# A change to a kernel

A Trainium2 kernel in raw Bass. Each change is traced through the code before it is run; then its result is given, and at the end why.

## The reference

~~~python
import numpy as np
import jax
import jax.numpy as jnp
def _softmax(x, axis=-1):
    return jax.nn.softmax(x, axis=axis)
def _gelu(x):
    return jax.nn.gelu(x, approximate=True)
def _silu(x):
    return jax.nn.silu(x)
def _sigmoid(x):
    return jax.nn.sigmoid(x)
def _layernorm(x, axis=-1, eps=1e-05):
    m = jnp.mean(x, axis=axis, keepdims=True)
    v = jnp.var(x, axis=axis, keepdims=True)
    return (x - m) / jnp.sqrt(v + eps)
def _scatter_add(tgt, idx, src, axis=0):
    return tgt.at[idx].add(src)
def _segment_sum(src, seg, n):
    return jax.ops.segment_sum(src, seg, n)
kernel_name = 'mk_seq_preln_d1_jaxref_r4_dde111'
def setup_inputs(seed: int=0):
    np.random.seed(seed)
    _w = jnp.asarray
    def _L0_attn_setup():
        import jax, jax.numpy as jnp
        import numpy as np
        B, S, D, H = (2, 512, 256, 16)
        HD = D // H
        key = jax.random.key(seed)
        ks = jax.random.split(key, 16)
        sc = 0.02
        return {'hidden_states': jax.random.normal(ks[0], (B, S, D), jnp.float32), 'Wq': jax.random.normal(ks[1], (D, D), jnp.float32) * sc, 'bq': jnp.zeros((D,), jnp.float32), 'Wk': jax.random.normal(ks[2], (D, D), jnp.float32) * sc, 'bk': jnp.zeros((D,), jnp.float32), 'Wv': jax.random.normal(ks[3], (D, D), jnp.float32) * sc, 'bv': jnp.zeros((D,), jnp.float32), 'Wo': jax.random.normal(ks[4], (D, D), jnp.float32) * sc, 'bo': jnp.zeros((D,), jnp.float32), 'rel_W': jax.random.normal(ks[5], (3, 2 * D), jnp.float32) * sc, 'rel_b': jnp.zeros((3,), jnp.float32), 'logical_bias': jax.random.normal(ks[6], (H, 3), jnp.float32) * sc, 'gate_W': jax.random.normal(ks[7], (H, D), jnp.float32) * sc, 'gate_b': jnp.zeros((H,), jnp.float32)}
    _L0_attn_in = _L0_attn_setup()
    def _L0_ffn_setup():
        import jax, jax.numpy as jnp
        import numpy as np
        D_MODEL, D_FF, N_EXPERTS, TOP_K = (256, 1024, 8, 2)
        key = jax.random.key(seed)
        k0, k1, k2, k3 = jax.random.split(key, 4)
        x = jax.random.normal(k0, (2, 512, D_MODEL), dtype=jnp.float32)
        Wg = jax.random.normal(k1, (D_MODEL, N_EXPERTS), dtype=jnp.float32) * 0.02
        W1 = jax.random.normal(k2, (N_EXPERTS, D_MODEL, D_FF), dtype=jnp.float32) * 0.02
        b1 = jnp.zeros((N_EXPERTS, D_FF), dtype=jnp.float32)
        W2 = jax.random.normal(k3, (N_EXPERTS, D_FF, D_MODEL), dtype=jnp.float32) * 0.02
        b2 = jnp.zeros((N_EXPERTS, D_MODEL), dtype=jnp.float32)
        return {'x': x, 'Wg': Wg, 'W1': W1, 'b1': b1, 'W2': W2, 'b2': b2}
    _L0_ffn_in = _L0_ffn_setup()
    _d = {'L0_attn_hidden_states': _L0_attn_in['hidden_states'], 'L0_attn_Wq': _L0_attn_in['Wq'], 'L0_attn_bq': _L0_attn_in['bq'], 'L0_attn_Wk': _L0_attn_in['Wk'], 'L0_attn_bk': _L0_attn_in['bk'], 'L0_attn_Wv': _L0_attn_in['Wv'], 'L0_attn_bv': _L0_attn_in['bv'], 'L0_attn_Wo': _L0_attn_in['Wo'], 'L0_attn_bo': _L0_attn_in['bo'], 'L0_attn_rel_W': _L0_attn_in['rel_W'], 'L0_attn_rel_b': _L0_attn_in['rel_b'], 'L0_attn_logical_bias': _L0_attn_in['logical_bias'], 'L0_attn_gate_W': _L0_attn_in['gate_W'], 'L0_attn_gate_b': _L0_attn_in['gate_b'], 'L0_ffn_Wg': _L0_ffn_in['Wg'], 'L0_ffn_W1': _L0_ffn_in['W1'], 'L0_ffn_b1': _L0_ffn_in['b1'], 'L0_ffn_W2': _L0_ffn_in['W2'], 'L0_ffn_b2': _L0_ffn_in['b2']}
    _x0 = _d['L0_attn_hidden_states']
    _d['L0_attn_hidden_states'] = jax.random.normal(jax.random.fold_in(jax.random.key(seed), 1), (1, 4096, 256), dtype=_x0.dtype)
    del _x0
    return _d
def reference(L0_attn_hidden_states, L0_attn_Wq, L0_attn_bq, L0_attn_Wk, L0_attn_bk, L0_attn_Wv, L0_attn_bv, L0_attn_Wo, L0_attn_bo, L0_attn_rel_W, L0_attn_rel_b, L0_attn_logical_bias, L0_attn_gate_W, L0_attn_gate_b, L0_ffn_Wg, L0_ffn_W1, L0_ffn_b1, L0_ffn_W2, L0_ffn_b2):
    def _L0_attn_ref(hidden_states, Wq, bq, Wk, bk, Wv, bv, Wo, bo, rel_W, rel_b, logical_bias, gate_W, gate_b):
        import jax, jax.numpy as jnp
        import numpy as np
        B, S, D, H = (2, 512, 256, 16)
        HD = D // H
        x = hidden_states
        b, s, d = x.shape
        h = gate_W.shape[0]
        hd = d // h
        scale = hd ** 0.5
        q = (x @ Wq.T + bq).reshape(b, s, h, hd)
        k = (x @ Wk.T + bk).reshape(b, s, h, hd)
        v = (x @ Wv.T + bv).reshape(b, s, h, hd)
        attn_scores = jnp.einsum('bihd,bjhd->bhij', q, k) / scale
        li = x @ rel_W[:, :d].T
        lj = x @ rel_W[:, d:].T
        logits = li[:, :, None, :] + lj[:, None, :, :] + rel_b
        relation_probs = jax.nn.softmax(logits, axis=-1)
        bias = jnp.einsum('bijk,hk->bhij', relation_probs, logical_bias)
        gate = jax.nn.sigmoid(x @ gate_W.T + gate_b)
        gate = jnp.transpose(gate, (0, 2, 1))[..., None]
        attn_scores = attn_scores + gate * bias
        attn_weights = jax.nn.softmax(attn_scores, axis=-1)
        out = jnp.einsum('bhij,bjhd->bihd', attn_weights, v).reshape(b, s, d)
        return out @ Wo.T + bo
    def _L0_ffn_ref(x, Wg, W1, b1, W2, b2):
        import jax, jax.numpy as jnp
        import numpy as np
        D_MODEL, D_FF, N_EXPERTS, TOP_K = (256, 1024, 8, 2)
        B = x.shape[:-1]
        xs = x.reshape(-1, x.shape[-1])
        T = xs.shape[0]
        gate_logits = xs @ Wg
        weights, sel = jax.lax.top_k(gate_logits, TOP_K)
        weights = jax.nn.softmax(weights.astype(jnp.float32), axis=1).astype(x.dtype)
        h = jax.nn.relu(jnp.einsum('td,edf->etf', xs, W1) + b1[:, None, :])
        out_e = jnp.einsum('etf,efd->etd', h, W2) + b2[:, None, :]
        tok = jnp.arange(T)
        picked = out_e[sel, tok[:, None]]
        out = jnp.einsum('tk,tkd->td', weights, picked)
        return out.reshape(*B, x.shape[-1])
    x = L0_attn_hidden_states
    x = x + _L0_attn_ref(_layernorm(x, axis=-1), L0_attn_Wq, L0_attn_bq, L0_attn_Wk, L0_attn_bk, L0_attn_Wv, L0_attn_bv, L0_attn_Wo, L0_attn_bo, L0_attn_rel_W, L0_attn_rel_b, L0_attn_logical_bias, L0_attn_gate_W, L0_attn_gate_b)
    x = x + _L0_ffn_ref(_layernorm(x, axis=-1), L0_ffn_Wg, L0_ffn_W1, L0_ffn_b1, L0_ffn_W2, L0_ffn_b2)
    return x
_drawn_inputs = setup_inputs
def setup_inputs(seed=0):
    import zlib
    import numpy as np
    out = dict(_drawn_inputs(seed))
    spreads = {'L0_attn_bq': (0.0, 0.8),
     'L0_attn_bk': (0.0, 2.0),
     'L0_attn_bv': (0.0, 0.1),
     'L0_attn_bo': (0.0, 0.1),
     'L0_attn_rel_b': (0.0, 2.0),
     'L0_attn_gate_b': (0.0, 2.0),
     'L0_ffn_b1': (0.0, 0.286),
     'L0_ffn_b2': (0.0, 0.1)}
    factors = {'L0_attn_Wq': 8.0,
     'L0_attn_Wk': 8.0,
     'L0_attn_Wv': 8.0,
     'L0_attn_rel_W': 33.634,
     'L0_attn_logical_bias': 31.77,
     'L0_attn_gate_W': 53.621}
    for name, (base, spread) in spreads.items():
        noise = np.random.default_rng([zlib.crc32(name.encode()), seed]).standard_normal(out[name].shape)
        drawn = base * np.exp(spread * noise) if base else spread * noise
        out[name] = jnp.asarray(drawn.astype(out[name].dtype))
    for name, factor in factors.items():
        out[name] = (out[name] * factor).astype(out[name].dtype)
    return out
~~~

## The kernel

This version passes the check below. Parts that the changes do not touch are left out, as marked.

~~~python
from contextlib import ExitStack
import concourse.bass as bass
from concourse import mybir
F32 = mybir.dt.float32
F16 = mybir.dt.float16
U32 = mybir.dt.uint32
I32 = mybir.dt.int32
ALU = mybir.AluOpType
ACT = mybir.ActivationFunctionType
AX = mybir.AxisListType
P = 128
S, D, H, HD = 4096, 256, 16, 16
NT = S // P
KC = D // P
PAIRS = H // 2
HH = H // 2
NB, BI = 8, 16
IS = P // 2
JU = 512
UNITS = S // JU
SPU = 2 * JU // P
STEPS = 2 * NT
VW = HD + 1
VPAD = H * VW + 15
E, F, TOP = 8, 1024, 2
FT = F // P
TB = 512
BT = TB // P
NBLK = (TOP * S - E) // TB + E
PAD = NT // 2
GT = 4
GROUPS = NT // GT
EPS = 1e-5
EXP_MAX = 43.0
ROWS = 6 * BI
MX_FIRST, MX_LAST = 2, 57
MXU = S // 512
MXN = H * MXU
def mx_units(m):
    m = min(max(m - MX_FIRST, 0), MX_LAST - MX_FIRST)
    return m * MXN // (MX_LAST - MX_FIRST)
def in_chunks(eng, chunk):
    with eng.Fori(0, (NT - 2) // 2) as pair:
        chunk(pair * 2, 0, pair + 1, False)
        chunk(pair * 2 + 1, 1, pair + 1, False)
    chunk(NT - 2, 0, NT // 2, False)
    chunk(NT - 1, 1, NT // 2, True)
def bank_owner(jobs, n, ring=8):
# ... lines 49 to 51 left out
    return eng, sum(1 for e in jobs[:n - ring + 1] if e == eng)
def identity_into(nc, pool, t, zeroed, made):
    nc.gpsimd.memset(t, 0.0).then_inc(zeroed, 1)
    pool.wait_ge(zeroed, 1)
    nc.gpsimd.affine_select(out=t, in_=t, compare_op=ALU.not_equal, fill=1.0, base=0,
                            pattern=[[-1, P]], channel_multiplier=1).then_inc(made, 1)
def project_inputs(nc, kst, vp, hidden, wqT, bq, wkT, bk, wvT, bv, relT, rel_b, lbT, gwT, gate_b,
                   q_dram, c_dram, const_dram, dj_dram):
    with ExitStack() as ctx:
        def sb(name, shape, dt=F32):
            return ctx.enter_context(nc.sbuf_tensor("a_" + name, shape, dt))
        def sem(name):
            return ctx.enter_context(nc.semaphore("a_" + name))
        ps = ctx.enter_context(nc.psum_tensor("a_ps", [P, 8, 512], F32))
# ... lines 66 to 95 left out
        w_in, zeroed, ident_made, zero_made, ones_made = (sem(n) for n in (
            "w_in", "zeroed", "ident_made", "zero_made", "ones_made"))
# ... lines 98 to 111 left out
        N_W = 14
        block = ctx.enter_context(nc.Block())
        def act_before(n):
            return sum(1 for e in jobs[:n] if e == "act")
        def dve_before(n):
            return sum(1 for e in jobs[:n] if e == "dve")
# ... lines 118 to 171 left out
        def _(pool):
            nc.gpsimd.memset(zero16[:, :], 0.0).then_inc(zero_made, 1)
            identity_into(nc, pool, ident[:, :], zeroed, ident_made)
            nc.gpsimd.memset(vp[:, :, :], 1.0).then_inc(ones_made, 1)
            for i, r in enumerate((32, 96)):
                pool.wait_ge(ones_made, i + 1)
                nc.gpsimd.memset(kst[r:r + 16, :, :], 1.0).then_inc(ones_made, 1)
# ... lines 179 to 181 left out
            def link(ins):
                chain[0] += 1
                ins.then_inc(dve_step, 1)
                dve.wait_ge(dve_step, chain[0])
# ... lines 186 to 268 left out
        def _(act):
            for q in range(4):
                act.wait_ge(var_done, q + 1)
                nc.scalar.activation(std[:, 8 * q:8 * q + 8], rstd[:, 8 * q:8 * q + 8], ACT.Sqrt).then_inc(std_done, 1)
            for n, (kind, j) in enumerate(kinds):
                if n == first_qk:
                    act.wait_ge(dve_job, dve_before(first_qk))
                    nc.scalar.activation(gate[:, :, :], g[:, :, 0:H], ACT.Exp, scale=-1.0).then_inc(ez_done, 1)
                    act.wait_ge(w_in, 16 * N_W)
                    nc.scalar.mul(bqk[:, 0:2], bqk[:, 0:2], HD ** -0.5).then_inc(act_step, 1)
                    act.wait_ge(act_step, 1)
                if jobs[n] != "act":
                    continue
                act.wait_ge(pe_job, n + 1)
                if kind == "T":
                    nc.scalar.copy(xnT[:, j % 2, (j // 2) * 512:(j // 2) * 512 + 512], ps[:, n % 8, :]).then_inc(act_job, 1)
                if kind == "DJ":
                    if j == 0:
                        act.wait_ge(qk_split, 64)
                    if j >= 2:
                        act.wait_ge(dj_out[j % 2], 16 * (j // 2))
                    nc.scalar.copy(qk32[0:3, j % 2, :], ps[0:3, n % 8, :]).then_inc(act_job, 1)
                if kind == "QK":
                    if j >= 2:
                        act.wait_ge(qk_split, 2 * (j - 1))
                    m = j // 8
                    nc.scalar.activation(qk32[:, j % 2, :], ps[:, n % 8, :], ACT.Identity, bias=bqk[:, m:m + 1],
                                         scale=HD ** -0.5 if m < 2 else 1.0).then_inc(act_job, 1)
        @block.tensor
        def _(pe):
            pe.wait_ge(ident_made, 1)
            for n, (kind, j) in enumerate(kinds):
                own = bank_owner(jobs, n)
# ... lines 302 to 335 left out
def attend(nc, kst, vp, dj_dram, q_dram, c_dram, const_dram, r_dram, m_dram, att_dram):
    with ExitStack() as ctx:
        def sb(name, shape, dt=F32):
            return ctx.enter_context(nc.sbuf_tensor("b_" + name, shape, dt))
        def sem(name):
            return ctx.enter_context(nc.semaphore("b_" + name))
        sc = ctx.enter_context(nc.psum_tensor("b_sc", [P, 2, 2, 512], F32))
        mx = ctx.enter_context(nc.psum_tensor("b_mx", [P, 2, 512], F32))
        acc = ctx.enter_context(nc.psum_tensor("b_acc", [P, 4, P], F32))
        tail = ctx.enter_context(nc.psum_tensor("b_tail", [P, 4, P], F32))
        dj = sb("dj", [P, 3, S])
        rst = sb("rst", [ROWS, 2, NB, JU], F16)
        pr = sb("pr", [P, 2, HH * P])
        qm = sb("qm", [P, 2, PAIRS, 2, P], F16)
        cm = sb("cm", [ROWS, 2, 2, NB, HH, BI], F16)
        cval = sb("cval", [ROWS, 2, NB, H], F16)
        eye = sb("eye", [ROWS, BI], F16)
        ident = sb("ident", [P, P])
        const = sb("const", [P, 2, H + 4])
        ex = sb("ex", [P, 2, 2, JU])
        rhi = sb("rhi", [P, 2, JU], F16)
        rlo = sb("rlo", [P, 2, JU], F16)
        mxp = sb("mxp", [P, H, MXU])
# ... lines 359 to 361 left out
        oT = sb("oT", [P, 4, P])
        rl = sb("rl", [P, H])
        att = sb("att", [P, H, HD])
        names = ("zeroed", "ident_made", "eye_made", "dj_in", "q_zeroed", "att_zeroed",
                 "q_in", "m_in", "const_in0", "const_in1", "cval_in0", "cval_in1", "c_made",
                 "scores_ready", "p_ready", "pv_done", "mx_ready", "mx_used", "m_step", "m_neg", "m_turned", "m_parts",
                 "m_out", "d_ready", "e_ready", "sum_ready", "ln_ready", "r_ready", "hi_ready", "lo_ready",
                 "r_out00", "r_out01", "r_out10", "r_out11", "r_in0", "r_in1",
                 "acc_read", "o_turned", "att_step", "att_made", "att_out", "att_free", "sp_waited")
        s = {n: sem(n) for n in names}
        block = ctx.enter_context(nc.Block())
        def r_stored(eng, x, u, k):
            if u >= 0:
                eng.wait_ge(s[f"r_out{k}{u % 2}"], 32 * (UNITS // 2 * x + u // 2 + 1))
            elif not (isinstance(x, int) and x == 0):
                eng.wait_ge(s[f"r_out{k}1"], 32 * (UNITS // 2 * x))
        def waited(sp):
            sp.sem_inc(s["sp_waited"], 1)
        def sp_q(sp, x, par):
            for ab in range(2):
                sp.dma_start(qm[64 * ab:64 * ab + 64, par, :, ab, :],
                             q_dram[bass.ds(x, 1), ab].rearrange("o r q t -> r (o q) t")).then_inc(s["q_in"], 16)
        def sp_consts(sp, x, par):
            sp.dma_start(cval[:, par].rearrange("r b h -> r (b h)"),
                         c_dram[bass.ds(x, 1)].rearrange("o a k (i b) h -> (o a k i) (b h)", b=NB)).then_inc(s[f"cval_in{par}"], 16)
            sp.dma_start(const[:, par], const_dram[bass.ds(x, 1)].rearrange("o p n -> (o p) n")).then_inc(s[f"const_in{par}"], 16)
        def sp_write_r(sp, x, u):
            for k in range(2):
                sp.wait_ge(s["lo_ready"], 16 * x + 2 * u + k + 1)
                waited(sp)
                for part, t in ((0, rhi), (1, rlo)):
                    sp.dma_start(r_dram[bass.ds(x, 1), u, part, k].rearrange("o (i b) j -> b (o i) j", b=NB), t[:, k]).then_inc(
                        s[f"r_out{k}{u % 2}"], 16)
# ... lines 395 to 402 left out
        def sp_m(sp, x, par):
            sp.wait_ge(s["m_parts"], 3 * x + 3)
            waited(sp)
            if not (isinstance(x, int) and x == 0):
                sp.wait_ge(s["m_in"], 32 * x)
            sp.dma_start(m_dram[:, :, :], mparts[:, :, :]).then_inc(s["m_out"], 16)
            sp.wait_ge(s["m_out"], 16 * x + 16)
            for ab in range(2):
                sp.dma_start(qm[64 * ab + 32:64 * ab + 35, par, :, ab, :],
                             m_dram.rearrange("(q ab) s i -> ab s q i", ab=2)[ab]).then_inc(s["m_in"], 16)
        @block.sync
        def _(sp):
            for d in range(3):
                sp.dma_start(dj[:, d, :], dj_dram[d].partition_broadcast(P)).then_inc(s["dj_in"], 16)
            sp.wait_ge(s["q_zeroed"], 1)
            for x in range(2):
                sp_consts(sp, x, x)
            sp_q(sp, 0, 0)
            sp.wait_ge(s["att_zeroed"], 1)
            sp.dma_start(att_dram[0], att[:, :, :].rearrange("p h w -> p (h w)")).then_inc(s["att_out"], 16)
            for u in range(UNITS):
                sp_write_r(sp, 0, u)
            sp_read_r(sp, 0, 0, UNITS // 2)
            sp_m(sp, 0, 0)
            sp_q(sp, 1, 1)
            def chunk(c, par, nth, last):
                more = not last and not (isinstance(c, int) and c + 2 >= NT)
                if more:
                    sp_consts(sp, c + 2, par)
                for u in range(UNITS):
                    if u + 1 < UNITS:
                        if u > 0:
                            sp.wait_ge(s["scores_ready"], STEPS * c + SPU * u)
                        sp_read_r(sp, c, u + 1, UNITS // 2 * (c + 1) + (0 if last else len(range((u + 1) % 2, u, 2))))
                    else:
                        sp.wait_ge(s["att_out"], 16 * c + 16)
                        sp.sem_inc(s["att_free"], 1)
                        if not last:
                            sp.wait_ge(s["scores_ready"], STEPS * c + SPU * u)
                            sp_read_r(sp, c + 1, 0, UNITS // 2 * (c + 2))
                    if not last:
                        if u + 1 == UNITS:
                            sp_m(sp, c + 1, 1 - par)
                        sp_write_r(sp, c + 1, u)
                if more:
                    sp.wait_ge(s["scores_ready"], STEPS * c + STEPS)
                    waited(sp)
                    sp_q(sp, c + 2, par)
                sp.wait_ge(s["att_made"], c + 1)
                waited(sp)
                sp.dma_start(att_dram[bass.ds(c, 1)].rearrange("o p n -> (o p) n"),
                             att[:, :, :].rearrange("p h w -> p (h w)")).then_inc(s["att_out"], 16)
            in_chunks(sp, chunk)
            sp.wait_ge(s["att_out"], 16 * NT + 16)
        def pool_c(pool, x, par, nth):
            pool.wait_ge(s[f"cval_in{par}"], 16 * nth)
            if not (isinstance(x, int) and x < 2):
                pool.wait_ge(s["scores_ready"], STEPS * (x - 1))
            for half in range(2):
                nc.gpsimd.tensor_tensor(cm[:, par, half],
                                        cval[:, par, :, HH * half:HH * half + HH].unsqueeze(3).broadcast_to([ROWS, NB, HH, BI]),
                                        eye[:, :].unsqueeze(1).unsqueeze(1).broadcast_to([ROWS, NB, HH, BI]),
                                        ALU.mult).then_inc(s["c_made"], 1)
        def pool_r(pool, x):
            for u in range(UNITS):
                for k in range(2):
                    g = 16 * x + 2 * u + k
                    pool.wait_ge(s["e_ready"], 2 * g + 2)
                    nc.gpsimd.tensor_tensor(ex[:, k, 0], ex[:, k, 0], ex[:, k, 1], ALU.add).then_inc(s["sum_ready"], 1)
                    pool.wait_ge(s["hi_ready"], g + 1)
                    nc.gpsimd.tensor_tensor(rlo[:, k], ex[:, k, 0], rhi[:, k], ALU.subtract).then_inc(s["lo_ready"], 1)
        @block.gpsimd
        def _(pool):
            identity_into(nc, pool, ident[:, :], s["zeroed"], s["ident_made"])
            nc.gpsimd.memset(qm[:, :, :, :, :], 0.0).then_inc(s["q_zeroed"], 1)
            nc.gpsimd.memset(att[:, :, :], 0.0).then_inc(s["att_zeroed"], 1)
            nc.gpsimd.memset(eye[:, :], 0.0).then_inc(s["eye_made"], 1)
            for n in range(ROWS // BI):
                pool.wait_ge(s["eye_made"], n + 1)
                nc.gpsimd.affine_select(out=eye[:, :], in_=eye[:, :], compare_op=ALU.not_equal, fill=1.0,
                                        base=-BI * n, pattern=[[-1, BI]], channel_multiplier=1).then_inc(s["eye_made"], 1)
            pool.wait_ge(s["eye_made"], ROWS // BI + 1)
            pool_c(pool, 0, 0, 1)
            pool_r(pool, 0)
            pool_c(pool, 1, 1, 1)
            def chunk(c, par, nth, last):
                if not last:
                    pool_r(pool, c + 1)
                if not last and not (isinstance(c, int) and c + 2 >= NT):
                    pool_c(pool, c + 2, par, nth + 1)
            in_chunks(pool, chunk)
        def act_r_exp(act, x, u, k):
            act.wait_ge(s["d_ready"], 2 * (16 * x + 2 * u + k) + 2)
            for n, sign in enumerate(((1.0, 1.0), (-1.0, 1.0))[k]):
                nc.scalar.activation(ex[:, k, n], ex[:, k, n], ACT.Exp, scale=sign).then_inc(s["e_ready"], 1)
        def act_r_inv(act, x, u, k):
            g = 16 * x + 2 * u + k
            act.wait_ge(s["sum_ready"], g + 1)
            nc.scalar.activation(ex[:, k, 0], ex[:, k, 0], ACT.Ln, bias=1.0).then_inc(s["ln_ready"], 1)
            act.wait_ge(s["ln_ready"], g + 1)
            nc.scalar.activation(ex[:, k, 0], ex[:, k, 0], ACT.Exp, scale=-1.0).then_inc(s["r_ready"], 1)
        @block.scalar
        def _(act):
            nc.scalar.preload_act_table_set("natural_log_exp_and_others")
            for u in range(UNITS):
                for k in range(2):
                    act_r_exp(act, 0, u, k)
                    act_r_inv(act, 0, u, k)
            def chunk(c, par, nth, last):
                for m in range(STEPS):
                    act.wait_ge(s["scores_ready"], STEPS * c + m + 1)
                    if m >= 2:
                        act.wait_ge(s["pv_done"], STEPS * c + m - 1)
                    nc.scalar.activation(pr[:, m % 2, :], sc[:, m % 2].rearrange("p a b -> p (a b)"),
                                         ACT.Exp).then_inc(s["p_ready"], 1)
                    if not last:
                        u, k, at = m // SPU, m % SPU // 4, m % 4
                        if at == 1:
                            act_r_exp(act, c + 1, u, k)
                        if at == 2:
                            act_r_inv(act, c + 1, u, k)
            in_chunks(act, chunk)
        def dve_max(dve, x, n):
            dve.wait_ge(s["mx_ready"], MXN * x + n + 1)
            nc.vector.tensor_reduce(mxp[:, n // MXU, n % MXU:n % MXU + 1], mx[:, n % 2, :], AX.X, ALU.max).then_inc(s["mx_used"], 1)
        def dve_r_diff(dve, x, par, nth, u, k):
            g = 16 * x + 2 * u + k
            if u == 0 and k == 0:
                dve.wait_ge(s[f"const_in{par}"], 16 * nth)
            if not (isinstance(g, int) and g < 2):
                dve.wait_ge(s["lo_ready"], g - 1)
            cols = slice(u * JU, u * JU + JU)
            for n, (d, b, limit, op) in enumerate((((0, 0, EXP_MAX, ALU.min), (1, 1, EXP_MAX, ALU.min)),
                                                   ((0, 0, -EXP_MAX, ALU.max), (2, 3, EXP_MAX, ALU.min)))[k]):
                nc.vector.tensor_scalar(ex[:, k, n], dj[:, d, cols], const[:, par, b:b + 1], limit, ALU.add,
                                        op).then_inc(s["d_ready"], 1)
        def dve_r_hi(dve, x, u, k):
            g = 16 * x + 2 * u + k
            dve.wait_ge(s["r_ready"], g + 1)
            r_stored(dve, x, u - 1, k)
            nc.vector.tensor_copy(rhi[:, k], ex[:, k, 0]).then_inc(s["hi_ready"], 1)
        def dve_m(dve, x, par):
            dve.wait_ge(s["mx_used"], MXN * x + MXN)
            nc.vector.tensor_reduce(mrow[:, :], mxp[:, :, :], AX.X, ALU.max).then_inc(s["m_step"], 1)
            dve.wait_ge(s["m_step"], 4 * x + 1)
            nc.vector.scalar_tensor_tensor(out=mrow[:, :], in0=mrow[:, :], scalar=-1.0, in1=const[:, par, 4:4 + H],
                                           op0=ALU.mult, op1=ALU.subtract).then_inc(s["m_neg"], 1)
            dve.wait_ge(s["m_turned"], x + 1)
            nc.vector.tensor_copy(mT[:, :], tail[0:H, 0, :]).then_inc(s["m_step"], 1)
            dve.wait_ge(s["m_step"], 4 * x + 2)
            if not (isinstance(x, int) and x == 0):
                dve.wait_ge(s["m_out"], 16 * x)
            nc.vector.tensor_copy(mparts[:, 0], mT[:, :]).then_inc(s["m_parts"], 1)
            dve.wait_ge(s["m_parts"], 3 * x + 1)
            nc.vector.tensor_tensor(mT[:, :], mT[:, :], mparts[:, 0], ALU.subtract).then_inc(s["m_step"], 1)
            dve.wait_ge(s["m_step"], 4 * x + 3)
            nc.vector.tensor_copy(mparts[:, 1], mT[:, :]).then_inc(s["m_parts"], 1)
            dve.wait_ge(s["m_parts"], 3 * x + 2)
            nc.vector.tensor_tensor(mT[:, :], mT[:, :], mparts[:, 1], ALU.subtract).then_inc(s["m_step"], 1)
            dve.wait_ge(s["m_step"], 4 * x + 4)
            nc.vector.tensor_copy(mparts[:, 2], mT[:, :]).then_inc(s["m_parts"], 1)
            dve.wait_ge(s["m_parts"], 3 * x + 3)
        def dve_out(dve, c):
            dve.wait_ge(s["pv_done"], STEPS * c + STEPS)
            nc.vector.tensor_copy(oT[:, :, :], acc[:, :, :]).then_inc(s["acc_read"], 1)
            dve.wait_ge(s["o_turned"], c + 1)
            t = tail[:, :, :].rearrange("p g (c w) -> p (g c) w", w=32)
            nc.vector.reciprocal(rl[:, :], t[:, :, HD]).then_inc(s["att_step"], 1)
            dve.wait_ge(s["att_step"], c + 1)
            dve.wait_ge(s["att_free"], c + 1)
            nc.vector.tensor_tensor(att[:, :, :], t[:, :, 0:HD], rl[:, :].unsqueeze(2).broadcast_to([P, H, HD]),
                                    ALU.mult).then_inc(s["att_made"], 1)
        @block.vector
        def _(dve):
            dve.wait_ge(s["dj_in"], 48)
            for m in range(STEPS):
                u, k, at = m // SPU, m % SPU // 4, m % 4
                if at == 0:
                    dve_r_diff(dve, 0, 0, 1, u, k)
                for n in range(2 * m, 2 * m + 2):
                    dve_max(dve, 0, n)
                if at == 3:
                    dve_r_hi(dve, 0, u, k)
            dve_m(dve, 0, 0)
            def chunk(c, par, nth, last):
                for m in range(STEPS):
                    if last:
                        break
                    u, k, at = m // SPU, m % SPU // 4, m % 4
                    if at == 0:
                        dve_r_diff(dve, c + 1, 1 - par, nth + par, u, k)
                    for n in range(mx_units(m), mx_units(m + 1)):
                        dve_max(dve, c + 1, n)
                    if at == 3:
                        dve_r_hi(dve, c + 1, u, k)
                    if m == MX_LAST:
                        dve_m(dve, c + 1, 1 - par)
                dve_out(dve, c)
            in_chunks(dve, chunk)
        def pe_scores(pe, c, par, m, between=lambda: None):
            jt, half = m // 2, m % 2
            if m == 0:
                pe.wait_ge(s["m_in"], 32 * c + 32)
                pe.wait_ge(s["c_made"], 2 * c + 2)
            if m % SPU == 0:
                u = m // SPU
                pe.wait_ge(s[f"r_in{u % 2}"], 32 * (UNITS // 2 * c + u // 2 + 1))
            if m >= 2:
                pe.wait_ge(s["p_ready"], STEPS * c + m - 1)
            u, j0 = m // SPU, jt % 4 * P
            for p in range(4):
                pair = 4 * half + p
                for side in range(2):
                    pe.matmul(sc[:, half, side, p * P:p * P + P], kst[:, pair, jt * P:jt * P + P],
                              qm[:, par, pair, :, side * IS:side * IS + IS], start=(p == 0), stop=False,
                              skip_group_check=True)
            between()
            for b in range(NB):
                side, i0 = b // (NB // 2), b % (NB // 2) * BI
                out = sc[:, half, side, :].rearrange("p (h i) -> p h i", h=HH)[:, :, i0:i0 + BI]
                ins = pe.matmul(out, rst[:, u % 2, b, j0:j0 + P], cm[:, par, half, b], start=False,
                                stop=(b % (NB // 2) == NB // 2 - 1), skip_group_check=True)
            ins.then_inc(s["scores_ready"], 1)
        def pe_max(pe, x, par, n):
            head, j0 = n // MXU, n % MXU * 512
            if not (isinstance(x, int) and x == 0 and n < 2):
                pe.wait_ge(s["mx_used"], MXN * x + n - 1)
            pe.matmul(mx[:, n % 2, :], qm[:, par, head // 2, head % 2, :], kst[:, head // 2, j0:j0 + 512],
                      start=True, stop=True).then_inc(s["mx_ready"], 1)
        def pe_pv(pe, c, m):
            jt, half = m // 2, m % 2
            pe.wait_ge(s["p_ready"], STEPS * c + m + 1)
            for k in range(HH):
                h = HH * half + k
                ins = pe.matmul(acc[32 * (h % 4):32 * (h % 4) + 32, h // 4, :], vp[:, jt, VW * h:VW * h + 32],
                                pr[:, half].rearrange("p (a h i) -> p h a i", a=2, h=HH)[:, k], start=(m == 0 and k < 4), stop=(jt == NT - 1),
                                skip_group_check=True)
            ins.then_inc(s["pv_done"], 1)
        def pe_m(pe, x):
            pe.wait_ge(s["m_neg"], x + 1)
            pe.transpose(tail[0:H, 0, :], mrow[:, :], ident[:, :]).then_inc(s["m_turned"], 1)
        @block.tensor
        def _(pe):
            pe.wait_ge(s["ident_made"], 1)
            pe.wait_ge(s["q_in"], 32)
            for n in range(MXN):
                pe_max(pe, 0, 0, n)
            pe_m(pe, 0)
            pe_scores(pe, 0, 0, 0)
            pe_scores(pe, 0, 0, 1)
            def chunk(c, par, nth, last):
                for m in range(STEPS):
                    units = [] if last else list(range(mx_units(m), mx_units(m + 1)))
                    def max_unit():
                        if units:
                            if units[0] == 0:
                                pe.wait_ge(s["q_in"], 32 * c + 64)
                            pe_max(pe, c + 1, 1 - par, units.pop(0))
                    if 0 < m < STEPS - 1:
                        pe_scores(pe, c, par, m + 1, max_unit)
                    elif m > 0 and not last:
                        pe_scores(pe, c + 1, 1 - par, 0)
                    max_unit()
                    pe_pv(pe, c, m)
                    max_unit()
                    if m == MX_LAST and not last:
                        pe_m(pe, c + 1)
                if not last:
                    pe_scores(pe, c + 1, 1 - par, 1)
                pe.wait_ge(s["acc_read"], c + 1)
                for g in range(4):
                    ins = pe.transpose(tail[:, g, :], oT[:, g, :], ident[:, :])
                ins.then_inc(s["o_turned"], 1)
            in_chunks(pe, chunk)
def experts(nc, hidden, woT, bo, wg, w1, b1, w2, b2, att_dram, xs_dram, ys_dram, out):
    with ExitStack() as ctx:
        def sb(name, shape, dt=F32):
            return ctx.enter_context(nc.sbuf_tensor("c_" + name, shape, dt))
        def sem(name):
            return ctx.enter_context(nc.semaphore("c_" + name))
        ps = ctx.enter_context(nc.psum_tensor("c_ps", [P, 8, 512], F32))
# ... lines 684 to 718 left out
        slot = sb("slot", [P, NT, E])
# ... lines 720 to 744 left out
        for par in range(2):
# ... lines 746 to 754 left out
        def before(eng, n):
            return sum(1 for e in jobs[:n] if e == eng)
        N_W = 3
# ... lines 758 to 787 left out
        def _(sp):
            for dst, src in ((wo[:, :, :], woT.rearrange("(c p) n -> p c n", p=P)),
                             (wgs[:, :, :], wg.rearrange("(c p) n -> p c n", p=P)),
                             (bob[:, :], bo.partition_broadcast(P))):
                sp.dma_start(dst, src).then_inc(s["w_in"], 16)
            for q in range(4):
                t = slice(8 * q, 8 * q + 8)
                sp.dma_start(a[:, t, :], att_dram.rearrange("t p d -> p t d")[:, t, :]).then_inc(s[f"a_in{q}"], 16)
                sp.dma_start(x1[:, t, :], hidden.rearrange("o (t p) d -> p (o t) d", p=P)[:, t, :]).then_inc(s[f"h_in{q}"], 16)
            sp.wait_ge(s["zeroed"], 1)
            for b in range(NBLK):
                sp.dma_start(xs_dram[b * TB:b * TB + TB].rearrange("(p t) d -> p t d", t=BT),
                             zeros[:, :].unsqueeze(1).broadcast_to([P, BT, D])).then_inc(s["zero_out"], 16)
            sp.wait_ge(s["blk_made"], 1)
            fetch_first(sp, 0)
            fetch_second(sp, 0)
            sp.wait_ge(s["xs_out"], 16 * TOP * NT)
            for b in range(NBLK + 3):
                if b < NBLK:
                    fetch_x(sp, b)
                if 1 <= b < NBLK:
                    fetch_first(sp, b)
                if 2 <= b <= NBLK:
                    fetch_second(sp, b - 1)
                if b >= 3:
                    store(sp, b - 3)
            for g in range(GROUPS):
                t = slice(g * GT, g * GT + GT)
                sp.wait_ge(s["added"], TOP * GT * (g + 1))
                sp.dma_start(out.rearrange("o (t p) d -> p (o t) d", p=P)[:, t, :], x1[:, t, :]).then_inc(s["stored"], 16)
            sp.wait_ge(s["stored"], 16 * GROUPS)
# ... lines 819 to 1117 left out
def preln_attention_moe_kernel(nc, hidden, wqT, bq, wkT, bk, wvT, bv, woT, bo, relT, rel_b, lbT, gwT, gate_b,
                               wg, w1, b1, w2, b2, out):
    with ExitStack() as ctx:
        def dram(name, shape, dt=F32):
            return nc.dram_tensor(name, shape, dt, kind="Internal").ap()
        q_dram = dram("q_stacks", (NT, 2, 64, PAIRS, P), F16)
        c_dram = dram("c_values", (NT, 3, 2, P, H), F16)
        dj_dram = dram("key_logits", (3, S))
# ... lines 1126 to 1129 left out
        with ExitStack() as attention:
            kst = attention.enter_context(nc.sbuf_tensor("kst", [P, PAIRS, S], F16))
            vp = attention.enter_context(nc.sbuf_tensor("vp", [P, NT, VPAD], F32))
# ... lines 1133 to 1138 left out
_INS = [("L0_attn_hidden_states", False), ("L0_attn_Wq", True), ("L0_attn_bq", False), ("L0_attn_Wk", True),
# ... lines 1140 to 1143 left out
def kernel(**inputs):
# ... lines 1145 to 1150 left out
    for name, turned in _INS:
# ... lines 1152 to 1154 left out
        args.append(nc.dram_tensor(f"in_{name}_dram", a.shape, _mybir.dt.from_np(a.dtype), kind="ExternalInput").ap())
    args.append(nc.dram_tensor("out_0_dram", (1, S, D), _mybir.dt.float32, kind="ExternalOutput").ap())
# ... lines 1157 to 1160 left out
~~~

## The check

Each version is built for the chip and then run in the instruction-level simulator with its race detector on. The run must end, and the outputs must be finite and agree with the reference within bounds. A version can fail by a data race, a semaphore race, a deadlock, NaN or inf, wrong values, a read of memory that it has not written, or a refusal by the build. The simulator fills memory that was never written with NaN and refuses most reads of bytes that still belong to an earlier tile.

## Change 1, to the kernel above

~~~diff
--- before.py
+++ after.py
@@ -33,12 +33,15 @@
 EPS = 1e-5
 EXP_MAX = 43.0
 ROWS = 6 * BI
-MX_FIRST, MX_LAST = 2, 57
+MX_FIRST, MX_LAST = 1, 27
+MX_SLOTS, MX_RING = 5, 3
 MXU = S // 512
 MXN = H * MXU
-def mx_units(m):
-    m = min(max(m - MX_FIRST, 0), MX_LAST - MX_FIRST)
-    return m * MXN // (MX_LAST - MX_FIRST)
+def mx_units(jt, slot):
+    n = (min(max(jt, MX_FIRST), MX_LAST + 1) - MX_FIRST) * MX_SLOTS
+    if MX_FIRST <= jt <= MX_LAST:
+        n += slot
+    return n * MXN // ((MX_LAST + 1 - MX_FIRST) * MX_SLOTS)
 def in_chunks(eng, chunk):
     with eng.Fori(0, (NT - 2) // 2) as pair:
         chunk(pair * 2, 0, pair + 1, False)
@@ -340,12 +343,12 @@
         def sem(name):
             return ctx.enter_context(nc.semaphore("b_" + name))
         sc = ctx.enter_context(nc.psum_tensor("b_sc", [P, 2, 2, 512], F32))
-        mx = ctx.enter_context(nc.psum_tensor("b_mx", [P, 2, 512], F32))
+        mx = ctx.enter_context(nc.psum_tensor("b_mx", [P, MX_RING, 512], F32))
         acc = ctx.enter_context(nc.psum_tensor("b_acc", [P, 4, P], F32))
-        tail = ctx.enter_context(nc.psum_tensor("b_tail", [P, 4, P], F32))
-        dj = sb("dj", [P, 3, S])
+        tail = mx[:, MX_RING - 1, :].rearrange("p (g t) -> p g t", g=4)
+        dj = sb("dj", [P, 2, 3, JU])
         rst = sb("rst", [ROWS, 2, NB, JU], F16)
-        pr = sb("pr", [P, 2, HH * P])
+        pr = sb("pr", [P, 2, 2, HH * P])
         qm = sb("qm", [P, 2, PAIRS, 2, P], F16)
         cm = sb("cm", [ROWS, 2, 2, NB, HH, BI], F16)
         cval = sb("cval", [ROWS, 2, NB, H], F16)
@@ -362,12 +365,12 @@
         oT = sb("oT", [P, 4, P])
         rl = sb("rl", [P, H])
         att = sb("att", [P, H, HD])
-        names = ("zeroed", "ident_made", "eye_made", "dj_in", "q_zeroed", "att_zeroed",
+        names = ("zeroed", "ident_made", "eye_made", "dj_in0", "dj_in1", "q_zeroed", "att_zeroed",
                  "q_in", "m_in", "const_in0", "const_in1", "cval_in0", "cval_in1", "c_made",
                  "scores_ready", "p_ready", "pv_done", "mx_ready", "mx_used", "m_step", "m_neg", "m_turned", "m_parts",
                  "m_out", "d_ready", "e_ready", "sum_ready", "ln_ready", "r_ready", "hi_ready", "lo_ready",
                  "r_out00", "r_out01", "r_out10", "r_out11", "r_in0", "r_in1",
-                 "acc_read", "o_turned", "att_step", "att_made", "att_out", "att_free", "sp_waited")
+                 "acc_read", "o_turned", "att_step", "att_made", "att_out", "att_free", "sp_waited", "pool_waited")
         s = {n: sem(n) for n in names}
         block = ctx.enter_context(nc.Block())
         def r_stored(eng, x, u, k):
@@ -381,6 +384,8 @@
             for ab in range(2):
                 sp.dma_start(qm[64 * ab:64 * ab + 64, par, :, ab, :],
                              q_dram[bass.ds(x, 1), ab].rearrange("o r q t -> r (o q) t")).then_inc(s["q_in"], 16)
+        def sp_dj(sp, u):
+            sp.dma_start(dj[:, u % 2], dj_dram[:, u * JU:u * JU + JU].partition_broadcast(P)).then_inc(s[f"dj_in{u % 2}"], 16)
         def sp_consts(sp, x, par):
             sp.dma_start(cval[:, par].rearrange("r b h -> r (b h)"),
                          c_dram[bass.ds(x, 1)].rearrange("o a k (i b) h -> (o a k i) (b h)", b=NB)).then_inc(s[f"cval_in{par}"], 16)
@@ -412,8 +417,8 @@
                              m_dram.rearrange("(q ab) s i -> ab s q i", ab=2)[ab]).then_inc(s["m_in"], 16)
         @block.sync
         def _(sp):
-            for d in range(3):
-                sp.dma_start(dj[:, d, :], dj_dram[d].partition_broadcast(P)).then_inc(s["dj_in"], 16)
+            for u in range(2):
+                sp_dj(sp, u)
             sp.wait_ge(s["q_zeroed"], 1)
             for x in range(2):
                 sp_consts(sp, x, x)
@@ -422,6 +427,7 @@
             sp.dma_start(att_dram[0], att[:, :, :].rearrange("p h w -> p (h w)")).then_inc(s["att_out"], 16)
             for u in range(UNITS):
                 sp_write_r(sp, 0, u)
+                sp_dj(sp, (u + 2) % UNITS)
             sp_read_r(sp, 0, 0, UNITS // 2)
             sp_m(sp, 0, 0)
             sp_q(sp, 1, 1)
@@ -444,6 +450,8 @@
                         if u + 1 == UNITS:
                             sp_m(sp, c + 1, 1 - par)
                         sp_write_r(sp, c + 1, u)
+                        if more or u + 2 < UNITS:
+                            sp_dj(sp, (u + 2) % UNITS)
                 if more:
                     sp.wait_ge(s["scores_ready"], STEPS * c + STEPS)
                     waited(sp)
@@ -463,12 +471,32 @@
                                         cval[:, par, :, HH * half:HH * half + HH].unsqueeze(3).broadcast_to([ROWS, NB, HH, BI]),
                                         eye[:, :].unsqueeze(1).unsqueeze(1).broadcast_to([ROWS, NB, HH, BI]),
                                         ALU.mult).then_inc(s["c_made"], 1)
-        def pool_r(pool, x):
+        def pool_d(pool, x, par, nth, u, k):
+            if u == 0 and k == 0:
+                pool.wait_ge(s[f"const_in{par}"], 16 * nth)
+            if k == 0:
+                pool.wait_ge(s[f"dj_in{u % 2}"], 16 * (UNITS // 2 * x + u // 2 + 1))
+            g = 16 * x + 2 * u + k
+            if not (isinstance(g, int) and g < 2):
+                pool.wait_ge(s["lo_ready"], g - 1)
+            pool.sem_inc(s["pool_waited"], 1)
+            for n, (d, b, limit, op) in enumerate((((0, 0, EXP_MAX, ALU.min), (1, 1, EXP_MAX, ALU.min)),
+                                                   ((0, 0, -EXP_MAX, ALU.max), (2, 3, EXP_MAX, ALU.min)))[k]):
+                nc.gpsimd.tensor_scalar(ex[:, k, n], dj[:, u % 2, d], const[:, par, b:b + 1], limit, ALU.add,
+                                        op).then_inc(s["d_ready"], 1)
+        def pool_r(pool, x, par, nth):
+            pool_d(pool, x, par, nth, 0, 0)
             for u in range(UNITS):
                 for k in range(2):
                     g = 16 * x + 2 * u + k
                     pool.wait_ge(s["e_ready"], 2 * g + 2)
                     nc.gpsimd.tensor_tensor(ex[:, k, 0], ex[:, k, 0], ex[:, k, 1], ALU.add).then_inc(s["sum_ready"], 1)
+                    if k == 0 or u + 1 < UNITS:
+                        pool_d(pool, x, par, nth, u + k, 1 - k)
+                    pool.wait_ge(s["r_ready"], g + 1)
+                    r_stored(pool, x, u - 1, k)
+                    pool.sem_inc(s["pool_waited"], 1)
+                    nc.gpsimd.tensor_copy(rhi[:, k], ex[:, k, 0]).then_inc(s["hi_ready"], 1)
                     pool.wait_ge(s["hi_ready"], g + 1)
                     nc.gpsimd.tensor_tensor(rlo[:, k], ex[:, k, 0], rhi[:, k], ALU.subtract).then_inc(s["lo_ready"], 1)
         @block.gpsimd
@@ -483,11 +511,11 @@
                                         base=-BI * n, pattern=[[-1, BI]], channel_multiplier=1).then_inc(s["eye_made"], 1)
             pool.wait_ge(s["eye_made"], ROWS // BI + 1)
             pool_c(pool, 0, 0, 1)
-            pool_r(pool, 0)
+            pool_r(pool, 0, 0, 1)
             pool_c(pool, 1, 1, 1)
             def chunk(c, par, nth, last):
                 if not last:
-                    pool_r(pool, c + 1)
+                    pool_r(pool, c + 1, 1 - par, nth + par)
                 if not last and not (isinstance(c, int) and c + 2 >= NT):
                     pool_c(pool, c + 2, par, nth + 1)
             in_chunks(pool, chunk)
@@ -509,39 +537,23 @@
                     act_r_exp(act, 0, u, k)
                     act_r_inv(act, 0, u, k)
             def chunk(c, par, nth, last):
-                for m in range(STEPS):
-                    act.wait_ge(s["scores_ready"], STEPS * c + m + 1)
-                    if m >= 2:
-                        act.wait_ge(s["pv_done"], STEPS * c + m - 1)
-                    nc.scalar.activation(pr[:, m % 2, :], sc[:, m % 2].rearrange("p a b -> p (a b)"),
-                                         ACT.Exp).then_inc(s["p_ready"], 1)
+                for jt in range(NT):
+                    for half in range(2):
+                        act.wait_ge(s["scores_ready"], STEPS * c + 2 * jt + half + 1)
+                        nc.scalar.activation(pr[:, jt % 2, half, :], sc[:, half].rearrange("p a b -> p (a b)"),
+                                             ACT.Exp).then_inc(s["p_ready"], 1)
                     if not last:
-                        u, k, at = m // SPU, m % SPU // 4, m % 4
-                        if at == 1:
+                        u, k = jt // 4, jt % 4 // 2
+                        if jt % 2 == 0:
                             act_r_exp(act, c + 1, u, k)
-                        if at == 2:
+                        else:
                             act_r_inv(act, c + 1, u, k)
             in_chunks(act, chunk)
         def dve_max(dve, x, n):
             dve.wait_ge(s["mx_ready"], MXN * x + n + 1)
-            nc.vector.tensor_reduce(mxp[:, n // MXU, n % MXU:n % MXU + 1], mx[:, n % 2, :], AX.X, ALU.max).then_inc(s["mx_used"], 1)
-        def dve_r_diff(dve, x, par, nth, u, k):
-            g = 16 * x + 2 * u + k
-            if u == 0 and k == 0:
-                dve.wait_ge(s[f"const_in{par}"], 16 * nth)
-            if not (isinstance(g, int) and g < 2):
-                dve.wait_ge(s["lo_ready"], g - 1)
-            cols = slice(u * JU, u * JU + JU)
-            for n, (d, b, limit, op) in enumerate((((0, 0, EXP_MAX, ALU.min), (1, 1, EXP_MAX, ALU.min)),
-                                                   ((0, 0, -EXP_MAX, ALU.max), (2, 3, EXP_MAX, ALU.min)))[k]):
-                nc.vector.tensor_scalar(ex[:, k, n], dj[:, d, cols], const[:, par, b:b + 1], limit, ALU.add,
-                                        op).then_inc(s["d_ready"], 1)
-        def dve_r_hi(dve, x, u, k):
-            g = 16 * x + 2 * u + k
-            dve.wait_ge(s["r_ready"], g + 1)
-            r_stored(dve, x, u - 1, k)
-            nc.vector.tensor_copy(rhi[:, k], ex[:, k, 0]).then_inc(s["hi_ready"], 1)
-        def dve_m(dve, x, par):
+            nc.vector.tensor_reduce(mxp[:, n // MXU, n % MXU:n % MXU + 1], mx[:, n % MX_RING, :], AX.X, ALU.max).then_inc(s["mx_used"], 1)
+        def dve_m(dve, x, par, nth):
+            dve.wait_ge(s[f"const_in{par}"], 16 * nth)
             dve.wait_ge(s["mx_used"], MXN * x + MXN)
             nc.vector.tensor_reduce(mrow[:, :], mxp[:, :, :], AX.X, ALU.max).then_inc(s["m_step"], 1)
             dve.wait_ge(s["m_step"], 4 * x + 1)
@@ -563,7 +575,7 @@
             nc.vector.tensor_copy(mparts[:, 2], mT[:, :]).then_inc(s["m_parts"], 1)
             dve.wait_ge(s["m_parts"], 3 * x + 3)
         def dve_out(dve, c):
-            dve.wait_ge(s["pv_done"], STEPS * c + STEPS)
+            dve.wait_ge(s["pv_done"], NT * c + NT)
             nc.vector.tensor_copy(oT[:, :, :], acc[:, :, :]).then_inc(s["acc_read"], 1)
             dve.wait_ge(s["o_turned"], c + 1)
             t = tail[:, :, :].rearrange("p g (c w) -> p (g c) w", w=32)
@@ -574,42 +586,25 @@
                                     ALU.mult).then_inc(s["att_made"], 1)
         @block.vector
         def _(dve):
-            dve.wait_ge(s["dj_in"], 48)
-            for m in range(STEPS):
-                u, k, at = m // SPU, m % SPU // 4, m % 4
-                if at == 0:
-                    dve_r_diff(dve, 0, 0, 1, u, k)
-                for n in range(2 * m, 2 * m + 2):
-                    dve_max(dve, 0, n)
-                if at == 3:
-                    dve_r_hi(dve, 0, u, k)
-            dve_m(dve, 0, 0)
+            for n in range(MXN):
+                dve_max(dve, 0, n)
+            dve_m(dve, 0, 0, 1)
             def chunk(c, par, nth, last):
-                for m in range(STEPS):
-                    if last:
-                        break
-                    u, k, at = m // SPU, m % SPU // 4, m % 4
-                    if at == 0:
-                        dve_r_diff(dve, c + 1, 1 - par, nth + par, u, k)
-                    for n in range(mx_units(m), mx_units(m + 1)):
+                if not last:
+                    for n in range(MXN):
                         dve_max(dve, c + 1, n)
-                    if at == 3:
-                        dve_r_hi(dve, c + 1, u, k)
-                    if m == MX_LAST:
-                        dve_m(dve, c + 1, 1 - par)
+                    dve_m(dve, c + 1, 1 - par, nth + par)
                 dve_out(dve, c)
             in_chunks(dve, chunk)
-        def pe_scores(pe, c, par, m, between=lambda: None):
-            jt, half = m // 2, m % 2
-            if m == 0:
+        def pe_scores(pe, c, par, jt, half, between):
+            u, j0 = jt // 4, jt % 4 * P
+            if jt == 0 and half == 0:
                 pe.wait_ge(s["m_in"], 32 * c + 32)
                 pe.wait_ge(s["c_made"], 2 * c + 2)
-            if m % SPU == 0:
-                u = m // SPU
+            if jt % 4 == 0 and half == 0:
                 pe.wait_ge(s[f"r_in{u % 2}"], 32 * (UNITS // 2 * c + u // 2 + 1))
-            if m >= 2:
-                pe.wait_ge(s["p_ready"], STEPS * c + m - 1)
-            u, j0 = m // SPU, jt % 4 * P
+            if not (isinstance(c, int) and c == 0 and jt == 0):
+                pe.wait_ge(s["p_ready"], STEPS * c + 2 * jt + half - 1)
             for p in range(4):
                 pair = 4 * half + p
                 for side in range(2):
@@ -625,18 +620,20 @@
             ins.then_inc(s["scores_ready"], 1)
         def pe_max(pe, x, par, n):
             head, j0 = n // MXU, n % MXU * 512
-            if not (isinstance(x, int) and x == 0 and n < 2):
-                pe.wait_ge(s["mx_used"], MXN * x + n - 1)
-            pe.matmul(mx[:, n % 2, :], qm[:, par, head // 2, head % 2, :], kst[:, head // 2, j0:j0 + 512],
+            if n == MX_RING - 1:
+                pe.wait_ge(s["mx_used"], MXN * x + 1)
+            elif not (isinstance(x, int) and x == 0 and n < MX_RING):
+                pe.wait_ge(s["mx_used"], MXN * x + n + 1 - MX_RING)
+            pe.matmul(mx[:, n % MX_RING, :], qm[:, par, head // 2, head % 2, :], kst[:, head // 2, j0:j0 + 512],
                       start=True, stop=True).then_inc(s["mx_ready"], 1)
-        def pe_pv(pe, c, m):
-            jt, half = m // 2, m % 2
-            pe.wait_ge(s["p_ready"], STEPS * c + m + 1)
-            for k in range(HH):
-                h = HH * half + k
-                ins = pe.matmul(acc[32 * (h % 4):32 * (h % 4) + 32, h // 4, :], vp[:, jt, VW * h:VW * h + 32],
-                                pr[:, half].rearrange("p (a h i) -> p h a i", a=2, h=HH)[:, k], start=(m == 0 and k < 4), stop=(jt == NT - 1),
-                                skip_group_check=True)
+        def pe_pv(pe, c, jt):
+            for half in range(2):
+                pe.wait_ge(s["p_ready"], STEPS * c + 2 * jt + half + 1)
+                for k in range(HH):
+                    h = HH * half + k
+                    ins = pe.matmul(acc[32 * (h % 4):32 * (h % 4) + 32, h // 4, :], vp[:, jt, VW * h:VW * h + 32],
+                                    pr[:, jt % 2, half].rearrange("p (a h i) -> p h a i", a=2, h=HH)[:, k],
+                                    start=(jt == 0 and half == 0 and k < 4), stop=(jt == NT - 1), skip_group_check=True)
             ins.then_inc(s["pv_done"], 1)
         def pe_m(pe, x):
             pe.wait_ge(s["m_neg"], x + 1)
@@ -648,27 +645,30 @@
             for n in range(MXN):
                 pe_max(pe, 0, 0, n)
             pe_m(pe, 0)
-            pe_scores(pe, 0, 0, 0)
-            pe_scores(pe, 0, 0, 1)
+            pe_scores(pe, 0, 0, 0, 0, lambda: None)
+            pe_scores(pe, 0, 0, 0, 1, lambda: None)
             def chunk(c, par, nth, last):
-                for m in range(STEPS):
-                    units = [] if last else list(range(mx_units(m), mx_units(m + 1)))
-                    def max_unit():
-                        if units:
-                            if units[0] == 0:
+                for jt in range(NT):
+                    slot = [0]
+                    def max_units():
+                        first, end = mx_units(jt, slot[0]), mx_units(jt, slot[0] + 1)
+                        slot[0] += 1
+                        for n in range(0 if last else first, 0 if last else end):
+                            if n == 0:
                                 pe.wait_ge(s["q_in"], 32 * c + 64)
-                            pe_max(pe, c + 1, 1 - par, units.pop(0))
-                    if 0 < m < STEPS - 1:
-                        pe_scores(pe, c, par, m + 1, max_unit)
-                    elif m > 0 and not last:
-                        pe_scores(pe, c + 1, 1 - par, 0)
-                    max_unit()
-                    pe_pv(pe, c, m)
-                    max_unit()
-                    if m == MX_LAST and not last:
+                            pe_max(pe, c + 1, 1 - par, n)
+                    max_units()
+                    if jt < NT - 1:
+                        for half in range(2):
+                            pe_scores(pe, c, par, jt + 1, half, max_units)
+                            max_units()
+                    elif not last:
+                        pe_scores(pe, c + 1, 1 - par, 0, 0, lambda: None)
+                    pe_pv(pe, c, jt)
+                    if jt == MX_LAST and not last:
                         pe_m(pe, c + 1)
                 if not last:
-                    pe_scores(pe, c + 1, 1 - par, 1)
+                    pe_scores(pe, c + 1, 1 - par, 0, 1, lambda: None)
                 pe.wait_ge(s["acc_read"], c + 1)
                 for g in range(4):
                     ins = pe.transpose(tail[:, g, :], oT[:, g, :], ident[:, :])
~~~

### Trace

**Step 1. The hunks.**
- Constants: `MX_FIRST, MX_LAST = 1, 27`, `MX_SLOTS, MX_RING = 5, 3`. `mx_units` now takes (jt, slot).
- Buffers: `mx` goes from 2 banks to 3 and `tail` becomes a view of `mx` bank 2. `dj` becomes a ring of two units, and `pr` gains a second jt slot.
- Semaphores: `dj_in` splits into `dj_in0` and `dj_in1`; `pool_waited` is new.
- SP: `sp_dj` loads one 512-key unit, at the start and after each `sp_write_r`.
- Pool: takes over the differences (`pool_d`) and the fp16 copy to `rhi`.
- ACT: loops per jt and half; the `pv_done` wait is gone.
- DVE: keeps only the maxima, `dve_m` (with a new `const_in` wait) and `dve_out` (`NT*c+NT`).
- PE: scores run one jt ahead, `pe_max` uses the ring of 3, and `pe_pv` handles both halves.

**Step 2. Space and operands.** PSUM is `sc` 4 banks, `mx` 3 and `acc` 1, which makes 8. In SBUF, `dj` shrinks from 48 KiB to 12 KiB per partition and `pr` grows from 8 to 16 KiB, so the total falls. Pool's new operands (`ex`, `dj`, `const`, `rhi`) are all in SBUF, so GpSimd's lack of a PSUM port is not touched. `dj[:, u % 2]` is [P,3,512], and the broadcast of `dj_dram[:, cols]` has the same shape.

**Step 3. `mx_units` coverage.** The divisor is 27·5 = 135. At jt=0 both ends are 0. At jt=1, slot 0 gives 0..0 and slot 1 gives 0..1, so n=0 is issued there with its `q_in` wait. jt=27, slot 4 ends at (130+5)·128//135 = 128. From jt=28 both ends are 128. Calls per jt below 31: one, then between and after for each of two halves, which is 5. End(jt,5) equals start(jt+1,0), so all 128 units are issued once, in order, before `pe_m` at jt=27.

**Step 4. The ring of `mx`.** For n≥3 the wait is `MXN*x + n - 2`, which means unit n-3 has been read: correct. Is n=0 safe for x≥1? Its bank 0 was last read by unit 126 of x-1, count 128x-1, but the wait asks only 128x-2. Unit 1 likewise asks one too few (127 needs 128x). However, PE has already passed `pe_m(x-1)`, whose `m_neg` follows DVE's `wait_ge(s["mx_used"], MXN * x + MXN)`. All 128 reads are therefore finished, and the short counts do no harm.

**Step 5. `tail` sharing bank 2.** Three writers use it: units n%3==2, `pe_m`, and the four output transposes.
- Max units then `pe_m(x)`: `m_neg` closes it, as above.
- `pe_m(c+1)` then the output transposes: PE waits `acc_read` c+1. DVE increments that in `dve_out(c)`, after `dve_m(c+1)` waited `m_step` past the copy of `tail` into `mT`.
- Transposes of c-1, then unit n=2 of x=c+1: the special wait `MXN*x + 1` needs `dve_max(x,0)`, which DVE's FIFO puts after both `tail` reads in `dve_out(c-1)`. The Trainium skill says the next DVE op does not start until the pipe empties. Units 0 and 1 are in other banks meanwhile.
- For x=1 the last `tail` reader is `dve_m(0)`, also ahead of `dve_max(1,0)`. For x=0, n=2 waits count 1, which unit 0 supplies.

No same-bank overlap of PE and DVE remains.

**Step 6. The removed `pv_done` wait on `pr`.** ACT writes `pr[jt%2, half]`, last read by `pe_pv(jt-2)`. Its only wait is `scores_ready` 64c+2jt+half+1. Scores(jt) are issued in iteration jt-1, after `pe_pv(jt-2)`. The Trainium skill states that matmuls start and complete in program order, so the increment implies that read is over. At the boundary, scores(c+1,0,0) are issued at jt=31, after pv(30), and exp writes slot 0, which pv(30) read. Slot 1 is rewritten by exp(c+1,1), whose scores follow pv(c,31). This is ordered.

**Step 7. `sc` reuse.** Scores(jt,half) wait 2jt+half-1, exactly exp(jt-1,half). With (c+1,0,0) that is 64(c+1)-1 = exp(c,31,0), and half 1 gives 64(c+1). The skipped case is only the literal c=0, jt=0. `pe_pv` waits 2jt+half+1: correct. `acc` starts at jt=0, half 0, k<4, once per quadrant, and PE waited `acc_read` before. `pv_done` now increments once per jt, so NT*c+NT matches.

**Step 8. The `dj` ring.** Units 0 and 1 are preloaded. After `sp_write_r(x,u)`, unit (u+2)%8 goes to the same slot. That write waited `lo_ready` up to 16x+2u+2, i.e. lo(u,1), which follows sums that needed both `pool_d` reads of unit u through `e_ready`. Counts: `dj_in0` gets units 0,2,4,6 = 64, then 80 for x=1; the wait gives 16(4+0+1) = 80. At c=30 `more` is false, and units 2..7 of x=31 still load, with 0 and 1 already loaded in chunk 29. Each semaphore has one load in flight.

**Step 9. Pool's chain.** `pool_d` runs for g=0, then g+1 inside iteration g, through 15, so ACT's `d_ready` 2g+2 counts hold. `pool_d(g+1)` waits lo(g-1), the last user of that `ex[:, k]`. `rhi` is rewritten after `r_stored(u-1)`, with `rlo` following it; each r_out step is 32 for two parts, as stored. lo waits `hi_ready`.

**Step 10. `const` overwrites.** `sp_consts(c+2, par)` follows `sp_write_r(c,7)` (Pool's reads done) and `sp_m(c)` (DVE's `const[:, par, 4:4+H]` read done). The new wait in `dve_m`: x=1 uses parity 1, nth 1; x=2 uses parity 0, nth 1+1 = 2. Both match.

**Step 11. Cycles of waits.** ACT at jt=4u+2k waits for `pool_d(g)`, which needs sum(g-1) from jt-2, lo(g-2), and `dj` unit u, loaded after `sp_write_r(u-2)`. SP's earlier wait there is scores 64c+8(u-2), long past. lo(g-2) needs the store of unit u-2, also past. PE at jt=31 needs `sp_m(c+1)`; SP reaches it after write 6 (ACT jt=27) and scores 64c+56, and `dve_m` needs nothing later than `pe_m` at jt=27. DVE enters chunk c's maxima after `att_free` c, given in SP's chunk c-1. `sp_read_r` is partly left out; its call arguments are unchanged. No cycle appears.

**Step 12. Weighing.** No fault was found. The riskiest access is unit n=2 writing the bank that `tail` aliases; `pe.wait_ge(s["mx_used"], MXN * x + 1)` closes it through DVE order. Remaining doubt lies in the unseen body of `sp_read_r` and in builder acceptance of Pool's two-op `tensor_scalar`. The forecast is a pass.

Verdict before the run: it passes the check (chance of passing: 84 in 100).

### Result

The version passed the check. It also gave the right result on a Trainium2 chip.

## Why change 1 passed

A near version produced NaN or inf:

~~~text
NonfiniteError: dt.float32@b_dj_set:[[3072, 128], [1, 512]]_acted has 1 nonfinite elements, 0.00152587890625%
~~~

From that version to this one (the hunks that bear on the fault; 3 others are left out):

~~~diff
--- before.py
+++ after.py
@@ -32,5 +32,5 @@
 GROUPS = NT // GT
 EPS = 1e-5
-SUM_MAX = 2.0 ** 62
+EXP_MAX = 43.0
 ROWS = 6 * BI
 MX_FIRST, MX_LAST = 1, 27
@@ -472,13 +472,26 @@
                                         eye[:, :].unsqueeze(1).unsqueeze(1).broadcast_to([ROWS, NB, HH, BI]),
                                         ALU.mult).then_inc(s["c_made"], 1)
-        def pool_r(pool, x):
+        def pool_d(pool, x, par, nth, u, k):
+            if u == 0 and k == 0:
+                pool.wait_ge(s[f"const_in{par}"], 16 * nth)
+            if k == 0:
+                pool.wait_ge(s[f"dj_in{u % 2}"], 16 * (UNITS // 2 * x + u // 2 + 1))
+            g = 16 * x + 2 * u + k
+            if not (isinstance(g, int) and g < 2):
+                pool.wait_ge(s["lo_ready"], g - 1)
+            pool.sem_inc(s["pool_waited"], 1)
+            for n, (d, b, limit, op) in enumerate((((0, 0, EXP_MAX, ALU.min), (1, 1, EXP_MAX, ALU.min)),
+                                                   ((0, 0, -EXP_MAX, ALU.max), (2, 3, EXP_MAX, ALU.min)))[k]):
+                nc.gpsimd.tensor_scalar(ex[:, k, n], dj[:, u % 2, d], const[:, par, b:b + 1], limit, ALU.add,
+                                        op).then_inc(s["d_ready"], 1)
+        def pool_r(pool, x, par, nth):
+            pool_d(pool, x, par, nth, 0, 0)
             for u in range(UNITS):
                 for k in range(2):
                     g = 16 * x + 2 * u + k
                     pool.wait_ge(s["e_ready"], 2 * g + 2)
-                    nc.gpsimd.tensor_tensor(ex[:, k, 0], ex[:, k, 0], ex[:, k, 1], ALU.add).then_inc(s["sum_made"], 1)
-                    pool.wait_ge(s["sum_made"], g + 1)
-                    pool.sem_inc(s["pool_waited"], 1)
-                    nc.gpsimd.tensor_scalar(ex[:, k, 0], ex[:, k, 0], SUM_MAX, None, ALU.min).then_inc(s["sum_ready"], 1)
+                    nc.gpsimd.tensor_tensor(ex[:, k, 0], ex[:, k, 0], ex[:, k, 1], ALU.add).then_inc(s["sum_ready"], 1)
+                    if k == 0 or u + 1 < UNITS:
+                        pool_d(pool, x, par, nth, u + k, 1 - k)
                     pool.wait_ge(s["r_ready"], g + 1)
                     r_stored(pool, x, u - 1, k)
@@ -499,23 +512,16 @@
             pool.wait_ge(s["eye_made"], ROWS // BI + 1)
             pool_c(pool, 0, 0, 1)
-            pool_r(pool, 0)
+            pool_r(pool, 0, 0, 1)
             pool_c(pool, 1, 1, 1)
             def chunk(c, par, nth, last):
                 if not last:
-                    pool_r(pool, c + 1)
+                    pool_r(pool, c + 1, 1 - par, nth + par)
                 if not last and not (isinstance(c, int) and c + 2 >= NT):
                     pool_c(pool, c + 2, par, nth + 1)
             in_chunks(pool, chunk)
-        def act_r_exp(act, x, par, nth, u, k):
-            g = 16 * x + 2 * u + k
-            if u == 0 and k == 0:
-                act.wait_ge(s[f"const_in{par}"], 16 * nth)
-            if not (isinstance(g, int) and g < 2):
-                act.wait_ge(s["lo_ready"], g - 1)
-            if k == 0:
-                act.wait_ge(s[f"dj_in{u % 2}"], 16 * (UNITS // 2 * x + u // 2 + 1))
-            for n, (d, b, sign) in enumerate((((0, 0, 1.0), (1, 1, 1.0)), ((0, 2, -1.0), (2, 3, 1.0)))[k]):
-                nc.scalar.activation(ex[:, k, n], dj[:, u % 2, d], ACT.Exp, bias=const[:, par, b:b + 1],
-                                     scale=sign).then_inc(s["e_ready"], 1)
+        def act_r_exp(act, x, u, k):
+            act.wait_ge(s["d_ready"], 2 * (16 * x + 2 * u + k) + 2)
+            for n, sign in enumerate(((1.0, 1.0), (-1.0, 1.0))[k]):
+                nc.scalar.activation(ex[:, k, n], ex[:, k, n], ACT.Exp, scale=sign).then_inc(s["e_ready"], 1)
         def act_r_inv(act, x, u, k):
             g = 16 * x + 2 * u + k
~~~

The easiest thing to break when the differences moved from `dve_r_diff` to `pool_d` was the order of clamp and exponential. Here Pool writes `dj + const` limited by `EXP_MAX` (43.0), and ACT applies `ACT.Exp` only after waiting on `d_ready`. For k=0 both terms take `ALU.min` with 43. For k=1 the first term takes `ALU.max` with -43 and is then read with `scale=-1.0`, and the second takes `ALU.min`. So no exponent exceeds 43, and a sum is at most 2·e^43, about 9.5e18, which is far inside fp32.

The near version computed `ACT.Exp` straight from `dj[:, u % 2, d]` with the `const` bias, and limited only the later sum with `SUM_MAX`. Its message names `b_dj_set` with row step 3072 = 2·3·512 and shape 128×512. One nonfinite element of 65536 is the printed 0.00152587890625%. So one activation result, likely an overflow to inf, was nonfinite before the `min` could act; the message does not say which of the four activations it was. The deciding rule, that a nonfinite value on the way fails, comes from the check and the message. On a chip, `ALU.min` would likely have turned inf into 2^62; not run.

The kernel before the change was protected by the same clamp in `dve_r_diff`.

The trace in hindsight. The pass rested on steps 4 to 8 (bank ring, `tail` alias, `pr`, `sc` and `dj` reuse), and their counts recompute correctly. The near version's fault was not examined: step 9 counts `pool_d` waits without mentioning `EXP_MAX`. Step 1's "after each `sp_write_r`" is false: with `if more or u + 2 < UNITS`, chunk 30 loads nothing after u=6 and u=7, as step 8 implies. Step 5 cites that the next DVE op "does not start until the pipe empties" but omits the Trainium skill's qualifier that an op that is not held starts earlier; the FIFO order it also names remains. The result settles the two open doubts, the builder's acceptance of Pool's two-op `tensor_scalar` and the left-out `sp_read_r`.

To carry over. When a bounded difference feeding `ACT.Exp` moves to another engine, check that the limit still applies to the exponent before the exponential; limiting the sum afterwards leaves a nonfinite value that this check reports.
